# A change to a kernel

A Trainium2 kernel in Tile. Each change is traced through the code before it is run; then its result is given, and at the end why.

## The inputs

From the reference program:

~~~python
kernel_name = 'mk_adj_resnorm_d4_adj_128_71c0ae'
~~~

The reference program's inputs, by name, type and shape:

~~~text
x: float32 [16, 1024, 128]
adj: int32 [16, 1024, 1024]
L0_gnn_kernel_1: float32 [128, 256]
L0_gnn_bias_1: float32 [256]
L0_gnn_gamma_1: float32 [256]
L0_gnn_beta_1: float32 [256]
L0_gnn_kernel_2: float32 [256, 128]
L0_gnn_bias_2: float32 [128]
L0_gnn_gamma_2: float32 [128]
L0_gnn_beta_2: float32 [128]
L1_gnn_W: float32 [128, 128]
L1_gnn_b_W: float32 [128]
L1_gnn_a1: float32 [128]
L1_gnn_a2: float32 [128]
L1_gnn_b_a: float32 []
L2_gnn_a_0: float32 [128]
L2_gnn_a_1: float32 [128]
L2_gnn_a_2: float32 [128]
L2_gnn_a_3: float32 [128]
L3_gnn_a_0: float32 [128, 1]
L3_gnn_a_1: float32 [128, 1]
L3_gnn_a_2: float32 [128, 1]
L3_gnn_a_3: float32 [128, 1]
~~~

## The kernel

This version passes the check below. Parts that the changes do not touch are left out, as marked.

~~~python
from contextlib import ExitStack
import concourse.bass as bass
import concourse.tile as tile
from concourse import mybir
from concourse.masks import make_identity
from concourse._compat import with_exitstack
F32 = mybir.dt.float32
I32 = mybir.dt.int32
U8 = mybir.dt.uint8
AF = mybir.ActivationFunctionType
ALU = mybir.AluOpType
AX = mybir.AxisListType
PSUM = bass.MemoryType.PSUM
P = 128
BN_EPS = 0.001
LN_EPS = 1e-5
SLOPE = 0.2
NEG0 = -1e30
NEG = -9e15 / SLOPE
V_BIAS1, V_GAMMA1, V_BETA1, V_BIAS2, V_GAMMA2, V_BETA2, V_BW, V_A1, V_A2, V_L2, V_L3 = (
    0, 2, 4, 6, 7, 8, 9, 10, 11, 12, 16)
N_VECS = 20
BF16 = mybir.dt.bfloat16
F8 = mybir.dt.float8e4
U32 = mybir.dt.uint32
# ... lines 26 to 31 stand in the diff
    tc: tile.TileContext,
    x: bass.AP,
    adj: bass.AP,
    adjt: bass.AP,
    k1: bass.AP,
    k2: bass.AP,
    w1: bass.AP,
    vecs: bass.AP,
    b_w: bass.AP,
    b_a: bass.AP,
    out: bass.AP,
):
    nc = tc.nc
    B, N, D = x.shape
    assert D == P and N % 512 == 0
    C = N // P
    H = N // 512
    G = C // 4
    const = ctx.enter_context(tc.tile_pool(name="const", bufs=1))
    state = ctx.enter_context(tc.tile_pool(name="state", bufs=1))
    small = ctx.enter_context(tc.tile_pool(name="small", bufs=4))
    ps_big = ctx.enter_context(tc.tile_pool(name="ps_big", bufs=2, space=PSUM))
    ps_tr = ctx.enter_context(tc.tile_pool(name="ps_tr", bufs=2, space=PSUM))
    ps_acc = ctx.enter_context(tc.tile_pool(name="ps_acc", bufs=2, space=PSUM))
    ident = const.tile([P, P], F32, name="ident")
    make_identity(nc, ident)
    vec = const.tile([P, N_VECS], F32, name="vec")
    nc.sync.dma_start(vec, vecs)
# ... lines 60 to 65 left out
    bw_row = const.tile([P, D], F32, name="bw_row")
    nc.sync.dma_start(bw_row, b_w.to_broadcast([P, D]))
    ba_col = const.tile([P, 1], F32, name="ba_col")
    nc.sync.dma_start(ba_col, b_a.to_broadcast([P, 1]))
    a1_rep = const.tile([P, P], F32, name="a1_rep")
    nc.vector.tensor_copy(a1_rep, vec[:, V_A1:V_A1 + 1].to_broadcast([P, P]))
    neg_half = const.tile([P, C], F32, name="neg_half")
    nc.vector.memset(neg_half, -0.5)
    negm = const.tile([P, B * C], F32, name="negm")
    rsum = const.tile([P, B * C], F32, name="rsum")
    stats1 = const.tile([P, 2, B * H, 6], F32, name="stats1")
    stats2 = const.tile([P, B * H, 6], F32, name="stats2")
    hid = [state.tile([P, N], F32, name=f"hid{b}") for b in range(B)]
    def rsqrt(dst, var, eps, n):
        t = small.tile([P, C], F32, name="rs_t")
        nc.gpsimd.tensor_scalar(t[:, :n], var, eps, 1.0, ALU.add, ALU.mult)
        nc.gpsimd.tensor_tensor(dst, t[:, :n], neg_half[:, :n], ALU.pow)
    def transpose_to(dst, src):
        for g in range(G):
            pt = ps_tr.tile([P, 4, P], F32, name="pt")
            for k in range(4):
                c = 4 * g + k
                nc.tensor.transpose(pt[:, k, :], src[:, c * P:(c + 1) * P], ident)
            nc.scalar.copy(dst[:, 4 * g:4 * g + 4, :], pt)
    def batch_norm_affine(scale, shift, stats, bias, gamma, beta):
        mv = small.tile([P, 2], F32, name="bn_mv")
        nc.vector.bn_aggr(mv, stats)
        rstd = small.tile([P, 1], F32, name="bn_rstd")
        rsqrt(rstd, mv[:, 1:2], BN_EPS, 1)
        nc.vector.tensor_mul(scale, rstd, gamma)
        mean = small.tile([P, 1], F32, name="bn_mean")
        nc.vector.tensor_add(mean, mv[:, 0:1], bias)
        off = small.tile([P, 1], F32, name="bn_off")
        nc.vector.tensor_sub(off, bias, mean)
        nc.vector.scalar_tensor_tensor(shift, off, scale, beta, ALU.mult, ALU.add)
    with tc.tile_pool(name="l0", bufs=3) as l0, tc.tile_pool(name="wn", bufs=2) as wnp:
        def masked_logits(b, c, with_max):
            at = l0.tile([P, N], I32, name="at", bufs=4)
            nc.sync.dma_start(at, adjt[b, c * P:(c + 1) * P, :])
            pen = l0.tile([P, N], F32, name="pen", bufs=2)
            nc.vector.tensor_scalar(pen, at, 0.0, NEG0, ALU.is_equal, ALU.mult)
            lg = l0.tile([P, N], F32, name="lg")
            nc.vector.tensor_tensor(lg, at, pen, ALU.add)
            if with_max is not None:
                nc.vector.tensor_reduce(with_max, lg, AX.X, ALU.max)
            return lg
        for b in range(B):
            xn = l0.tile([P, C, D], F32, name="xn", bufs=2)
            nc.sync.dma_start(xn, x[b].rearrange("(c p) d -> p c d", p=P))
            for h in range(H):
                wn = wnp.tile([P, C, 512], F32, name="wn")
                for q in range(4):
                    c = 4 * h + q
                    col = b * C + c
                    mx = small.tile([P, 1], F32, name="mx")
                    lg = masked_logits(b, c, mx)
                    nc.vector.tensor_scalar(negm[:, col:col + 1], mx, -1.0, None, ALU.mult)
                    sm = small.tile([P, 1], F32, name="sm")
                    nc.scalar.activation(lg, lg, AF.Exp, bias=negm[:, col:col + 1], accum_out=sm)
                    rs = small.tile([P, 1], F32, name="rs")
                    nc.vector.reciprocal(rs, sm)
                    nc.vector.scalar_tensor_tensor(
                        rsum[:, col:col + 1], mx, 0.1 * NEG0, rs, ALU.is_gt, ALU.mult)
                    nc.vector.tensor_scalar(lg, lg, rsum[:, col:col + 1], None, ALU.mult)
                    transpose_to(wn[:, :, q * P:(q + 1) * P], lg)
                pz = ps_acc.tile([P, 512], F32, name="pacc")
                for i in range(C):
                    nc.tensor.matmul(pz, xn[:, i, :], wn[:, i, :], start=(i == 0), stop=(i == C - 1))
                cols = slice(h * 512, (h + 1) * 512)
                nc.vector.tensor_copy(hid[b][:, cols], pz)
                pr = ps_big.tile([P, 2, 512], F32, name="pbig")
                for s in range(2):
                    nc.tensor.matmul(pr[:, s, :], k1_sb[:, s * P:(s + 1) * P], hid[b][:, cols],
                                     start=True, stop=True)
                    nc.vector.bn_stats(stats1[:, s, b * H + h, :], pr[:, s, :])
        scale1 = const.tile([P, 2], F32, name="scale1")
        shift1 = const.tile([P, 2], F32, name="shift1")
        for s in range(2):
            batch_norm_affine(
                scale1[:, s:s + 1], shift1[:, s:s + 1], stats1[:, s].rearrange("p n k -> p (n k)"),
                vec[:, V_BIAS1 + s:V_BIAS1 + s + 1], vec[:, V_GAMMA1 + s:V_GAMMA1 + s + 1],
                vec[:, V_BETA1 + s:V_BETA1 + s + 1])
        for b in range(B):
            rbn = l0.tile([P, 2, N], F32, name="rbn", bufs=2)
            for h in range(H):
                cols = slice(h * 512, (h + 1) * 512)
                pr = ps_big.tile([P, 2, 512], F32, name="pbig")
                for s in range(2):
                    nc.tensor.matmul(pr[:, s, :], k1_sb[:, s * P:(s + 1) * P], hid[b][:, cols],
                                     start=True, stop=True)
                    nc.scalar.activation(rbn[:, s, cols], pr[:, s, :], AF.Identity,
                                         bias=shift1[:, s:s + 1], scale=scale1[:, s:s + 1])
            vn = l0.tile([P, C, D], F32, name="vn", bufs=2)
            for g in range(G):
                pv = ps_tr.tile([P, 4, P], F32, name="pt")
# ... lines 161 to 169 left out
            pp = [ps_acc.tile([P, 512], F32, name="pacc") for _ in range(H)]
# ... lines 171 to 176 left out
            for h in range(H):
                cols = slice(h * 512, (h + 1) * 512)
                nc.scalar.activation(hid[b][:, cols], pp[h], AF.Identity,
                                     bias=vec[:, V_BIAS2:V_BIAS2 + 1])
# ... lines 181 to 187 left out
    loads = ctx.enter_context(tc.tile_pool(name="loads", bufs=2))
    masks = ctx.enter_context(tc.tile_pool(name="masks", bufs=C))
    rows = ctx.enter_context(tc.tile_pool(name="rows", bufs=2))
    work = ctx.enter_context(tc.tile_pool(name="work", bufs=1))
    class Norm:
        def __init__(self):
            self.res = rows.tile([P, C, D], F32, name="res", bufs=1)
            self.mv = small.tile([P, C, 2], F32, name="ln_mv", bufs=2)
        def collect(self, c):
            st = small.tile([P, 6], F32, name="ln_st")
            nc.vector.bn_stats(st, self.res[:, c, :])
            nc.vector.bn_aggr(self.mv[:, c, :], st)
# ... lines 200 to 202 left out
            y = rows.tile([P, C, D], F32, name="xl")
# ... lines 204 to 208 left out
        norm = Norm()
        for g in range(G):
            pt = ps_tr.tile([P, 4, P], F32, name="pt")
# ... lines 212 to 218 left out
    def transposed(xl):
        xt = work.tile([P, N], F32, name="xt")
        transpose_to(xt.rearrange("p (c d) -> p c d", d=P), xl.rearrange("p c d -> p (c d)"))
        return xt
    def attention_layer(b, xin):
        xt = transposed(xin)
        ph = ps_big.tile([P, N], F32, name="pbig")
# ... lines 226 to 229 left out
        nc.scalar.activation(ht, ph, AF.Identity, bias=vec[:, V_BW:V_BW + 1])
        ps1 = ps_big.tile([P, N], F32, name="pbig")
# ... lines 232 to 234 left out
        s1 = work.tile([P, N], F32, name="s1")
        nc.scalar.copy(s1, ps1)
        ps2 = ps_tr.tile([P, 4, P], F32, name="pt")
# ... lines 238 to 242 left out
        hn = work.tile([P, C, D], F32, name="hn")
# ... lines 244 to 247 left out
        po = [ps_acc.tile([P, 512], F32, name="pacc") for _ in range(H)]
        for c in range(C):
            at = loads.tile([P, N], I32, name="adjt", bufs=3)
# ... lines 251 to 258 left out
            sm = small.tile([P, 1], F32, name="sm")
            nc.scalar.activation(e, e, AF.Exp, bias=nm, accum_out=sm)
            rs = small.tile([P, 1], F32, name="rs")
            nc.vector.reciprocal(rs, sm)
            hs = work.tile([P, D], F32, name="hs", bufs=2)
# ... lines 264 to 281 left out
    def relation_layer(xin, ms, v0):
        xt = transposed(xin)
        hw = []
        for k in range(4):
            t = work.tile([P, N], F32, name="hw", bufs=4)
            nc.scalar.mul(t, xt, vec[:, v0 + k:v0 + k + 1])
            hw.append(t)
        norm = Norm()
        def weights(c):
            e = work.tile([P, N], F32, name="e", bufs=3)
            nc.gpsimd.memset(e, NEG)
            for k in range(4):
                ps = ps_big.tile([P, N], F32, name="pbig")
                for h in range(H):
                    cols = slice(h * 512, (h + 1) * 512)
                    nc.tensor.matmul(ps[:, cols], hw[k][:, c * P:(c + 1) * P], xt[:, cols],
                                     start=True, stop=True)
                nc.vector.copy_predicated(e, ms[c][:, k, :], ps)
            nc.vector.scalar_tensor_tensor(e, e, SLOPE, e, ALU.mult, ALU.max)
            nm = small.tile([P, 1], F32, name="nm")
            nc.vector.tensor_reduce(nm, e, AX.X, ALU.max, negate=True)
            sm = small.tile([P, 1], F32, name="sm")
            nc.scalar.activation(e, e, AF.Exp, bias=nm, accum_out=sm)
            rs = small.tile([P, 1], F32, name="rs")
            nc.vector.reciprocal(rs, sm)
            return e, rs
        def combine(c, e, rs):
            et = work.tile([P, C, P], F32, name="et", bufs=2)
            transpose_to(et, e)
            po = ps_acc.tile([P, 512], F32, name="pacc")
            for m in range(C):
                nc.tensor.matmul(po[:, :D], et[:, m, :], xin[:, m, :], start=(m == 0),
                                 stop=(m == C - 1))
            nc.vector.scalar_tensor_tensor(norm.res[:, c, :], po[:, :D], rs, xin[:, c, :],
                                           ALU.mult, ALU.add)
            norm.collect(c)
        last = None
        for c in range(C):
            now = weights(c)
            if last is not None:
                combine(c - 1, *last)
            last = now
        combine(C - 1, *last)
        return norm.apply()
    for b in range(B):
        x0 = loads.tile([P, C, D], F32, name="x0")
        nc.sync.dma_start(x0, x[b].rearrange("(c p) d -> p c d", p=P))
        nc.scalar.activation(hid[b], hid[b], AF.Identity, bias=shift2, scale=scale2)
        xl = residual_of_transposed(hid[b], x0)
        xl = attention_layer(b, xl)
        ms = relation_masks(b)
        xl = relation_layer(xl, ms, V_L2)
        xl = relation_layer(xl, ms, V_L3)
        nc.gpsimd.dma_start(out[b].rearrange("(c p) d -> p c d", p=P), xl)
@with_exitstack
def fast_path(ctx, tc, x, adj, adjt, k1, k2, w1, vecs, b_w, b_a, out, bad):
    nc = tc.nc
    B, N, D = x.shape
    C = N // P
    H = N // 512
    G = C // 4
    const = ctx.enter_context(tc.tile_pool(name="fconst", bufs=1))
    small = ctx.enter_context(tc.tile_pool(name="fsmall", bufs=4))
    dram = ctx.enter_context(tc.tile_pool(name="fdram", bufs=1, space=bass.MemoryType.DRAM))
    ident = const.tile([P, P], F32, name="f_ident")
    make_identity(nc, ident)
    vec = const.tile([P, N_VECS], F32, name="f_vec")
    nc.sync.dma_start(vec, vecs)
# ... lines 350 to 353 left out
    w1a = const.tile([P, D + 1], F32, name="f_w1a")
    nc.sync.dma_start(w1a[:, :D], w1)
    bw_row = const.tile([P, D], F32, name="f_bw_row")
    nc.sync.dma_start(bw_row, b_w.to_broadcast([P, D]))
    ba_col = const.tile([P, 1], F32, name="f_ba_col")
    nc.sync.dma_start(ba_col, b_a.to_broadcast([P, 1]))
    neg_half = const.tile([P, C], F32, name="f_neg_half")
    nc.vector.memset(neg_half, -0.5)
    neg_shift = const.tile([P, 1], F32, name="f_neg_shift")
    nc.vector.memset(neg_shift, -SHIFT)
    sq_bias = const.tile([P, 1], F32, name="f_sq_bias")
    nc.vector.memset(sq_bias, -0.5)
    sums = const.tile([P, 3, B * C], F32, name="f_sums")
    squares = const.tile([P, B, C], F32, name="f_squares")
    people = dram.tile([B, P, N], F32, name="f_people")
    def rsqrt(dst, var, eps, n):
        t = small.tile([P, C], F32, name="f_rs_t")
        nc.gpsimd.tensor_scalar(t[:, :n], var, eps, 1.0, ALU.add, ALU.mult)
        nc.gpsimd.tensor_tensor(dst, t[:, :n], neg_half[:, :n], ALU.pow)
    srow = const.tile([P, B * C], F32, name="f_srow")
# ... lines 374 to 376 left out
    with tc.tile_pool(name="f_l0", bufs=2) as l0, tc.tile_pool(name="f_l0c", bufs=1) as l0c, \
            tc.tile_pool(name="f_l0p", bufs=6, space=PSUM) as l0p:
        K = D + 2
        xss, zss, zfs, yfs = [], [], [], []
        for i in range(2):
            xss.append(l0c.tile([P, C, 3, K], BF16, name=f"f_xs{i}"))
            nc.gpsimd.memset(xss[i][:, :, :, D:], 0.0)
            nc.gpsimd.memset(xss[i][:, :, 0, D:D + 1], 1.0)
            zss.append(l0c.tile([P, C, 3, K], BF16, name=f"f_zs{i}"))
            nc.gpsimd.memset(zss[i][:, :, :, D:], 0.0)
            zfs.append(l0c.tile([P, C, K], F32, name=f"f_zf{i}"))
            nc.gpsimd.memset(zfs[i][:, :, D:], 0.0)
            nc.gpsimd.memset(zfs[i][:, :, D:D + 1], 1.0)
            yfs.append(l0c.tile([P, C, K], F32, name=f"f_yf{i}"))
# ... lines 391 to 395 left out
        def gram(which, t):
            for c in range(C):
                nc.tensor.matmul(pg[:, which * K:(which + 1) * K], t[:, c, :D], t[:, c, :],
                                 start=False, stop=False)
        def split3(dst, src, n):
            rest = l0.tile([P, C, D + 1], F32, name="f_rest")
            nc.scalar.copy(dst[:, :, 0, :n], src)
            nc.vector.tensor_sub(rest[:, :, :n], src, dst[:, :, 0, :n])
            nc.scalar.copy(dst[:, :, 1, :n], rest[:, :, :n])
            nc.vector.tensor_sub(dst[:, :, 2, :n], rest[:, :, :n], dst[:, :, 1, :n])
        def load_adj(src, b, name):
            tiles = []
            for q in range(0, C, 2):
                t = l0.tile([P, 2, N], I32, name=name, bufs=6)
                nc.sync.dma_start(t, src[b, q * P:(q + 2) * P, :].rearrange("(c p) n -> p c n", p=P))
                tiles.append(t)
            return tiles
        def product(dst, tiles, moving):
            for c in range(C):
                pz = l0p.tile([P, 512], F32, name="f_pz")
                for j in range(C):
                    a8 = tiles[j // 2].bitcast(F8)
                    nc.tensor.matmul(
                        pz[:, :3 * K], a8[:, j % 2, c * 512:(c + 1) * 512:4],
                        moving[:, j].rearrange("p k d -> p (k d)"), start=(j == 0), stop=(j == C - 1))
                nc.vector.tensor_reduce(
                    dst[:, c, :D + 1], pz[:, :3 * K].rearrange("p (k d) -> p d k", k=3)[:, :D + 1, :],
                    AX.X, ALU.add)
# ... lines 424 to 427 left out
        def region(b):
            at = load_adj(adj, b, "f_at")
            xs, zs, zf = xss[b % 2], zss[b % 2], zfs[b % 2]
            if b + 1 < B:
                features(b + 1)
            zr = l0.tile([P, C, D + 1], F32, name="f_zr", bufs=1)
            for c in range(C):
                junk = l0.tile([P, N], BF16, name="f_junk", bufs=1)
                nc.scalar.activation(junk, at[c // 2][:, c % 2, :], AF.Square, bias=sq_bias,
                                     accum_out=squares[:, b, c:c + 1])
            product(zr, at, xs)
            cnt = small.tile([P, C], F32, name="f_cnt")
            nc.vector.tensor_scalar(cnt, zr[:, :, D], TINY, None, ALU.max)
            zw = l0.tile([P, C, D + 1], F32, name="f_zw", bufs=1)
            rs = zw[:, :, D]
            nc.vector.reciprocal(rs, cnt)
            rsb = zw[:, :, D:D + 1].to_broadcast([P, C, D])
            nc.vector.tensor_mul(zf[:, :, :D], zr[:, :, :D], rsb)
            nc.vector.tensor_mul(zw[:, :, :D], zf[:, :, :D], rsb)
            split3(zs, zw, D + 1)
            return zf, zs
        def spread(b, zf, zs):
            tiles = load_adj(adjt, b, "f_att")
            yf = yfs[b % 2]
            product(yf, tiles, zs)
            nc.gpsimd.tensor_copy(srow[:, b * C:(b + 1) * C], yf[:, :, D])
            nc.scalar.dma_start(people[b].rearrange("p (c d) -> p c d", d=D), yf[:, :, :D])
            gram(0, zf)
            return yf
        features(0)
        held, yf = None, None
        for b in range(B + 1):
            now = region(b) if b < B else None
            if yf is not None:
                gram(1, yf)
            yf = spread(b - 1, *held) if b else None
            held = now
# ... lines 465 to 473 stand in the diff
        nc.vector.tensor_mul(var, mean, mean)
        nc.vector.tensor_sub(var, square, var)
        rstd = small.tile([P, 1], F32, name="f_bn_rstd")
        rsqrt(rstd, var, BN_EPS, 1)
        nc.vector.tensor_mul(scale, rstd, gamma)
        off = small.tile([P, 1], F32, name="f_bn_off")
        nc.vector.tensor_mul(off, mean, scale)
        nc.vector.tensor_sub(shift, beta, off)
    def on_columns(name, *pairs):
        pt = ps_acc.tile([P, 512], F32, name="f_pacc")
        for i, (lhs, rhs) in enumerate(pairs):
            nc.tensor.matmul(pt[:, 0:1], lhs, rhs, start=(i == 0), stop=(i == len(pairs) - 1))
        dst = small.tile([P, 1], F32, name=name)
        nc.vector.tensor_copy(dst, pt[:, 0:1])
        return dst
    def on_rows(name, col):
        rep = small.tile([P, P], F32, name="f_rep")
        nc.vector.tensor_copy(rep, col.to_broadcast([P, P]))
        pt = ps_acc.tile([P, 512], F32, name="f_pacc")
        nc.tensor.matmul(pt[:, :P], rep, ident, start=True, stop=True)
        dst = const.tile([P, P], F32, name=name)
        nc.scalar.copy(dst, pt[:, :P])
        return dst
    nc.vector.tensor_scalar(grams, grams, total, None, ALU.mult)
    pt1 = ps_acc.tile([P, 512], F32, name="f_pacc")
    nc.tensor.matmul(pt1[:, :2 * D], grams[:, 0, :D], k1_sb, start=True, stop=True)
    kk = const.tile([P, 2 * D], F32, name="f_kk")
    nc.vector.tensor_tensor(kk, pt1[:, :2 * D], k1_sb, ALU.mult)
    k1t = const.tile([P, 2, P], F32, name="f_k1t")
    pk = ps_tr.tile([P, 4, P], F32, name="f_pt")
    for s in range(2):
        nc.tensor.transpose(pk[:, s, :], k1_sb[:, s * P:(s + 1) * P], ident)
    nc.scalar.copy(k1t, pk[:, 0:2, :])
# ... lines 507 to 509 left out
    for s in range(2):
        half = slice(s * P, (s + 1) * P)
        mean = on_columns("f_mean", (k1_sb[:, half], grams[:, 0, D:D + 1]))
        square = on_columns("f_square", (kk[:, half], ones[:, 0:1]))
        affine(scale1[:, s:s + 1], shift1[:, s:s + 1], mean, square,
               vec[:, V_GAMMA1 + s:V_GAMMA1 + s + 1], vec[:, V_BETA1 + s:V_BETA1 + s + 1])
        nc.vector.tensor_scalar(k2s[:, s, :], k2_sb[:, s, :], scale1[:, s:s + 1], None, ALU.mult)
    pm = ps_acc.tile([P, 512], F32, name="f_pacc")
    m = const.tile([P, D], F32, name="f_m")
    for s in range(2):
        nc.tensor.matmul(pm[:, :D], k1t[:, s, :], k2s[:, s, :], start=(s == 0), stop=(s == 1))
    nc.scalar.copy(m, pm[:, :D])
    row = on_columns("f_row", *((k2_sb[:, s, :], shift1[:, s:s + 1]) for s in range(2)))
    s2 = small.tile([P, B * C], F32, name="f_s2", bufs=1)
    ssum = small.tile([P, 2], F32, name="f_ssum")
    nc.vector.tensor_mul(s2, srow, srow)
    nc.vector.tensor_reduce(ssum[:, 0:1], srow, AX.X, ALU.add)
    nc.vector.tensor_reduce(ssum[:, 1:2], s2, AX.X, ALU.add)
    pss = ps_acc.tile([P, 512], F32, name="f_pacc")
    nc.tensor.matmul(pss[:, 0:2], ones, ssum, start=True, stop=True)
    sall = small.tile([P, 2], F32, name="f_sall")
    nc.vector.tensor_scalar(sall, pss[:, 0:2], total, None, ALU.mult)
    pt2 = ps_acc.tile([P, 512], F32, name="f_pacc")
    nc.tensor.matmul(pt2[:, :D], grams[:, 1, :D], m, start=True, stop=True)
    mm = const.tile([P, D], F32, name="f_mm")
    nc.vector.tensor_tensor(mm, pt2[:, :D], m, ALU.mult)
# ... lines 536 to 538 left out
    nc.vector.scalar_tensor_tensor(mean, row, sall[:, 0:1], mean, ALU.mult, ALU.add)
    nc.vector.tensor_scalar(cross, cross, 2.0, None, ALU.mult)
    nc.vector.scalar_tensor_tensor(cross, row, sall[:, 1:2], cross, ALU.mult, ALU.add)
    nc.vector.scalar_tensor_tensor(square, row, cross, square, ALU.mult, ALU.add)
    scale2 = const.tile([P, 1], F32, name="f_scale2")
    shift2 = const.tile([P, 1], F32, name="f_shift2")
    affine(scale2, shift2, mean, square, vec[:, V_GAMMA2:V_GAMMA2 + 1], vec[:, V_BETA2:V_BETA2 + 1])
    nc.vector.tensor_mul(row, row, scale2)
    scale2_rows = on_rows("f_scale2_rows", scale2)
    shift2_rows = on_rows("f_shift2_rows", shift2)
    row_rows = on_rows("f_row_rows", row)
    nc.vector.tensor_mul(m, m, scale2_rows)
    pw = ps_tr.tile([P, 4, P], F32, name="f_pt")
    nc.tensor.transpose(pw[:, 0, :], w1a[:, :D], ident)
    w1t = const.tile([P, P], F32, name="f_w1t")
    nc.scalar.copy(w1t, pw[:, 0, :])
    reps = const.tile([P, 2, P], F32, name="f_reps")
    nc.vector.tensor_copy(reps[:, 0, :], vec[:, V_A1:V_A1 + 1].to_broadcast([P, P]))
    nc.vector.tensor_copy(reps[:, 1, :], vec[:, V_BW:V_BW + 1].to_broadcast([P, P]))
    a12 = const.tile([P, 1], F32, name="f_a12")
    nc.vector.tensor_add(a12, vec[:, V_A1:V_A1 + 1], vec[:, V_A2:V_A2 + 1])
    pa = ps_acc.tile([P, 512], F32, name="f_pacc")
    nc.tensor.matmul(pa[:, 0:P], w1t, reps[:, 0, :], start=True, stop=True)
    wa1_rep = const.tile([P, P], F32, name="f_wa1_rep")
    nc.scalar.copy(wa1_rep, pa[:, 0:P])
    pb = ps_acc.tile([P, 512], F32, name="f_pacc")
    nc.tensor.matmul(pb[:, 0:1], w1t, vec[:, V_A2:V_A2 + 1], start=True, stop=True)
    nc.scalar.copy(w1a[:, D:D + 1], pb[:, 0:1])
    pd = ps_acc.tile([P, 512], F32, name="f_pacc")
    nc.tensor.matmul(pd[:, 0:1], reps[:, 1, :], a12, start=True, stop=True)
# ... lines 569 to 742 stand in the diff
    nc.vector.tensor_scalar(good[:, 0, :], flat, 1 / HIGH, None, ALU.is_ge)
    nc.vector.tensor_scalar(good[:, 1, :], flat, 1 / LOW, None, ALU.is_le)
    binary = const.tile([P, B * C], F32, name="f_binary")
    nc.vector.tensor_scalar(binary, squares.rearrange("p b c -> p (b c)"), 0.25 * N, None, ALU.is_equal)
    worst = const.tile([P, 2], F32, name="f_worst")
    nc.vector.tensor_reduce(worst[:, 0:1], good.rearrange("p k n -> p (k n)"), AX.X, ALU.min)
    nc.vector.tensor_reduce(worst[:, 1:2], binary, AX.X, ALU.min)
# ... lines 750 to 756 stand in the diff
    nc = tc.nc
    args = (x, adj, adjt, k1, k2, w1, vecs, b_w, b_a, out)
    with tc.tile_pool(name="flag", bufs=1) as flag:
        bad = flag.tile([1, 1], I32, name="bad")
        fast_path(tc, *args, bad)
        seen = nc.values_load(bad[0:1, 0:1], min_val=0, max_val=P)
        with tc.If(seen > 0):
            general_path(tc, *args)
def kernel(x, adj, L0_gnn_kernel_1, L0_gnn_bias_1, L0_gnn_gamma_1, L0_gnn_beta_1, L0_gnn_kernel_2,
           L0_gnn_bias_2, L0_gnn_gamma_2, L0_gnn_beta_2, L1_gnn_W, L1_gnn_b_W, L1_gnn_a1, L1_gnn_a2,
           L1_gnn_b_a, L2_gnn_a_0, L2_gnn_a_1, L2_gnn_a_2, L2_gnn_a_3, L3_gnn_a_0, L3_gnn_a_1,
           L3_gnn_a_2, L3_gnn_a_3):
    import numpy as np
    import concourse.bacc as bacc
    from concourse.bass_utils import run_bass_kernel_spmd
    vectors = [L0_gnn_bias_1, L0_gnn_gamma_1, L0_gnn_beta_1, L0_gnn_bias_2, L0_gnn_gamma_2,
               L0_gnn_beta_2, L1_gnn_b_W, L1_gnn_a1, L1_gnn_a2, L2_gnn_a_0, L2_gnn_a_1, L2_gnn_a_2,
               L2_gnn_a_3, L3_gnn_a_0, L3_gnn_a_1, L3_gnn_a_2, L3_gnn_a_3]
    vecs = np.concatenate([np.asarray(v).reshape(-1, P) for v in vectors]).T
    adj = np.asarray(adj)
    laid = {
        "x": np.asarray(x),
        "adj": adj,
        "adjt": adj.swapaxes(1, 2),
# ... lines 781 to 788 left out
    arrays, args = {}, []
    for name, a in laid.items():
        a = np.ascontiguousarray(a)
        arrays[f"in_{name}_dram"] = a
        args.append(nc.dram_tensor(f"in_{name}_dram", a.shape, mybir.dt.from_np(a.dtype),
                                   kind="ExternalInput").ap())
    args.append(nc.dram_tensor("out_0_dram", laid["x"].shape, F32, kind="ExternalOutput").ap())
    with tile.TileContext(nc) as tc:
        kernel_body(tc, *args)
    r = run_bass_kernel_spmd(nc, [arrays], core_ids=[0])
    return r.results[0]["out_0_dram"]
~~~

## The check

Each version is built for the chip and then run in the instruction-level simulator with its race detector on. The run must end, and the outputs must be finite and agree with the reference within bounds. A version can fail by a data race, a semaphore race, a deadlock, NaN or inf, wrong values, a read of memory that it has not written, or a refusal by the build. The simulator fills memory that was never written with NaN and refuses most reads of bytes that still belong to an earlier tile. Tile gives a tile its slot at its first write; tiles of one tag take their slots in the order in which the code first writes them, while other ready work may be reordered; a deadlock over slots is found when the kernel is built. The race detector takes semaphore waits and drains, with what follows from them, as order. Queue order serves between TensorE's matmuls and transposes, except in the row-tile case below; on another engine it does not order a compute instruction's write after an earlier compute instruction's read, whatever the distance. It also counts as data races, when nothing orders them, two engines on one PSUM bank and 32-partition quadrant, reads included; two matmuls from different row tiles of one tiling mode into one bank and quadrant; and two Pool instructions in which different Q7 cores both read or both write the same 16 partitions, the cores being counted from each operand's start partition. A wait on an engine's compute instruction covers its earlier compute instructions. Most reads of SBUF or PSUM bytes last written under another tensor's name are refused, padding included.

## Change 1, to the kernel above

~~~diff
--- before.py
+++ after.py
@@ -26,6 +26,90 @@
 TINY = 2.0 ** -9
 SHIFT = 40.0
 LOW, HIGH = 1e-26, 1e36
+ROWS = 5
+LANES = 2
+PE, ACT, DVE, POOL, SP = "PE", "ACT", "DVE", "POOL", "SP"
+class Plan:
+    HOP = 0.15
+    NEAR = 0.3
+    def __init__(self):
+        self.ops, self.classes, self.writer, self.readers = [], {}, {}, {}
+    def tiles(self, cls, tiles):
+        self.classes[cls] = tiles
+    def op(self, batch, engine, cost, fn, reads=(), writes=(), args=(), mods=(), take=None, late=0.0):
+        i = len(self.ops)
+        handle = ("handle", i) if take else None
+        reads = list(reads) + list(args)
+        writes = list(writes) + list(mods) + ([handle] if take else [])
+        deps = set()
+        for k in reads + writes:
+            if k in self.writer:
+                deps.add(self.writer[k])
+        for k in writes:
+            deps.update(self.readers.get(k, ()))
+        for k in reads:
+            self.readers.setdefault(k, []).append(i)
+        for k in writes:
+            self.writer[k] = i
+            self.readers[k] = []
+        deps.discard(i)
+        handles = ([handle] if take else []) + list(args) + list(mods)
+        self.ops.append((batch, engine, cost, fn, deps, take, handles, late))
+        return handle
+    def run(self):
+        n = len(self.ops)
+        users, last = [[] for _ in range(n)], {}
+        for i, op in enumerate(self.ops):
+            for d in op[4]:
+                users[d].append(i)
+            for h in op[6]:
+                last[h] = last.get(h, 0) + 1
+        waits = [len(op[4]) for op in self.ops]
+        ready = [0.0] * n
+        free = {cls: [(0.0, k) for k in range(len(t))] for cls, t in self.classes.items()}
+        where, clock, starts = {}, {}, [0.0] * n
+        pending = {}
+        for i in range(n):
+            if not waits[i]:
+                pending.setdefault(self.ops[i][1], []).append(i)
+        order = []
+        while len(order) < n:
+            best = None
+            for engine, group in pending.items():
+                for i in group:
+                    batch, _, _, _, _, take, _, _ = self.ops[i]
+                    at = max(clock.get(engine, 0.0), ready[i])
+                    if take:
+                        if not free[take]:
+                            continue
+                        at = max(at, min(free[take])[0])
+                    mark = (at // self.NEAR, batch, i)
+                    if best is None or mark < best[0]:
+                        best = (mark, at, i)
+            _, at, i = best
+            batch, engine, cost, _, _, take, handles, late = self.ops[i]
+            pending[engine].remove(i)
+            if take:
+                slot = min(free[take])
+                free[take].remove(slot)
+                where[handles[0]] = (take, slot[1])
+            end = at + cost + late
+            starts[i], clock[engine] = at, at + cost
+            order.append(i)
+            for h in handles:
+                last[h] -= 1
+                if not last[h]:
+                    cls, k = where[h]
+                    free[cls].append((end + self.HOP, k))
+            for u in users[i]:
+                waits[u] -= 1
+                hop = 0.0 if self.ops[u][1] == engine and not late else self.HOP
+                ready[u] = max(ready[u], end + hop)
+                if not waits[u]:
+                    pending.setdefault(self.ops[u][1], []).append(u)
+        for i in sorted(order, key=lambda i: starts[i]):
+            tiles = [self.classes[where[h][0]][where[h][1]] for h in self.ops[i][6]]
+            self.ops[i][3](*tiles)
 @with_exitstack
 def general_path(
     ctx: ExitStack,
@@ -465,9 +549,9 @@
         gram(1, yf)
         nc.tensor.matmul(pg[:, :2 * K], nothing[:, :P], nothing, start=False, stop=True)
         nc.scalar.copy(grams, pg[:, :2 * K].rearrange("p (k d) -> p k d", k=2))
-    ps_big = ctx.enter_context(tc.tile_pool(name="fps_big", bufs=2, space=PSUM))
-    ps_tr = ctx.enter_context(tc.tile_pool(name="fps_tr", bufs=2, space=PSUM))
-    ps_acc = ctx.enter_context(tc.tile_pool(name="fps_acc", bufs=2, space=PSUM))
+    between = ExitStack()
+    ps_tr = between.enter_context(tc.tile_pool(name="fps_tr", bufs=2, space=PSUM))
+    ps_acc = between.enter_context(tc.tile_pool(name="fps_acc", bufs=4, space=PSUM))
     total = 1.0 / (B * N)
     def affine(scale, shift, mean, square, gamma, beta):
         var = small.tile([P, 1], F32, name="f_bn_var")
@@ -569,174 +653,208 @@
     k0 = const.tile([P, 1], F32, name="f_k0")
     nc.vector.tensor_tensor(k0, pd[:, 0:1], ba_col, ALU.add)
     nc.vector.tensor_scalar(k0, k0, -0.8, None, ALU.mult)
-    loads = ctx.enter_context(tc.tile_pool(name="f_loads", bufs=1))
-    rows = ctx.enter_context(tc.tile_pool(name="f_rows", bufs=1))
-    work = ctx.enter_context(tc.tile_pool(name="f_work", bufs=2))
-    mats = ctx.enter_context(tc.tile_pool(name="f_mats", bufs=2 * C))
-    xls = [rows.tile([P, C, D + 1], F32, name=f"f_xl{i}") for i in range(4)]
-    for t in xls:
-        nc.gpsimd.memset(t[:, :, D:D + 1], 1.0)
-    def adj_rows(b, c):
-        at = loads.tile([P, N], I32, name="f_adjt", bufs=5)
-        nc.sync.dma_start(at, adjt[b, c * P:(c + 1) * P, :])
-        return at
-    class Layer:
-        def __init__(self, y):
-            self.y = y
-            self.res = work.tile([P, C, D], F32, name="f_res")
-            self.mv = small.tile([P, C, 2], F32, name="f_ln_mv")
-        def collect(self, c):
+    between.close()
+    ps_big = ctx.enter_context(tc.tile_pool(name="fps_big", bufs=1, space=PSUM))
+    ps_bank = ctx.enter_context(tc.tile_pool(name="fps_bank", bufs=1, space=PSUM))
+    lanes = ctx.enter_context(tc.tile_pool(name="f_lanes", bufs=1))
+    plan = Plan()
+    class Lane:
+        def __init__(self, i):
+            def tile(shape, name):
+                return lanes.tile(shape, F32, name=f"f_{name}_{i}")
+            self.rows = [tile([P, C, D + 1], f"rows{k}") for k in range(2)]
+            for t in self.rows:
+                nc.gpsimd.memset(t[:, :, D:D + 1], 1.0)
+            self.xt = tile([P, N], "xt")
+            self.hw = tile([P, N], "hw")
+            self.hn = tile([P, C, D], "hn")
+            self.e = [tile([P, N], f"e{k}") for k in range(2)]
+            self.mats = [tile([P, N], f"mat{c}") for c in range(C)]
+            self.mv = [tile([P, C, 2], f"mv{k}") for k in range(2)]
+            self.rstd = [tile([P, C], f"rstd{k}") for k in range(2)]
+            self.off = [tile([P, C], f"off{k}") for k in range(2)]
+            self.r = tile([P, C], "r")
+            self.sm = tile([P, C], "sm")
+    lane = [Lane(i) for i in range(LANES)]
+    plan.tiles("row", [lanes.tile([P, N], I32, name=f"f_adjt{i}") for i in range(ROWS)])
+    for cls, n in (("yn", 1), ("x0", 2), ("sr", 1)):
+        plan.tiles(cls, [lanes.tile([P, C, D], F32, name=f"f_{cls}{i}") for i in range(n)])
+    plan.tiles("big", [ps_big.tile([P, N], F32, name=f"f_pbig{i}") for i in range(2)])
+    plan.tiles("bank", [ps_bank.tile([P, 512], F32, name=f"f_pbank{i}") for i in range(4)])
+    def steps(b):
+        ln = lane[b % LANES]
+        def key(*name):
+            return (b % LANES, *name)
+        def keys(name, span):
+            return [key(name, i) for i in span]
+        def op(engine, cost, fn, reads=(), writes=(), **kw):
+            return plan.op(b, engine, cost, fn, reads, writes, **kw)
+        def fours(g):
+            return range(4 * g, 4 * g + 4)
+        def cols(g):
+            return slice(g * 512, (g + 1) * 512)
+        def adj_row(c, after):
+            return op(SP, 1.4, lambda t: nc.sync.dma_start(t, adjt[b, c * P:(c + 1) * P, :]),
+                      after, take="row", late=1.5)
+        def collect(t, v, c):
             st = small.tile([P, 6], F32, name="f_ln_st")
-            nc.vector.bn_stats(st, self.res[:, c, :])
-            nc.vector.bn_aggr(self.mv[:, c, :], st)
-        def norm(self, g):
+            nc.vector.bn_stats(st, t[:, c, :D])
+            nc.vector.bn_aggr(ln.mv[v][:, c, :], st)
+        def norm(v, g):
+            t, mv, rstd, off = ln.rows[v], ln.mv[v], ln.rstd[v], ln.off[v]
             four = slice(4 * g, 4 * g + 4)
-            rstd = small.tile([P, 4], F32, name="f_ln_rstd")
-            rsqrt(rstd, self.mv[:, four, 1], LN_EPS, 4)
-            off = small.tile([P, 4], F32, name="f_ln_off")
-            nc.vector.scalar_tensor_tensor(off, self.mv[:, four, 0], -1.0, rstd, ALU.mult, ALU.mult)
-            for k in range(4):
-                c = 4 * g + k
-                nc.scalar.activation(self.y[:, c, :D], self.res[:, c, :], AF.Identity,
-                                     bias=off[:, k:k + 1], scale=rstd[:, k:k + 1])
-    def transposed(xt, xl, g):
-        pt = ps_tr.tile([P, 4, P], F32, name="f_pt")
-        for k in range(4):
-            nc.tensor.transpose(pt[:, k, :], xl[:, 4 * g + k, :D], ident)
-        nc.scalar.copy(xt[:, g * 512:(g + 1) * 512], pt.rearrange("p k d -> p (k d)"))
-    def first_norm(b, y):
-        x0 = loads.tile([P, C, D], F32, name="f_x0")
-        nc.sync.dma_start(x0, x[b].rearrange("(c p) d -> p c d", p=P))
-        yn = loads.tile([P, C, D], F32, name="f_yn")
-        nc.sync.dma_start(yn, people[b].rearrange("p (c d) -> p c d", d=D))
-        base = loads.tile([P, C, D], F32, name="f_base")
-        nc.gpsimd.tensor_tensor(
-            base, srow[:, b * C:(b + 1) * C][:, :, None].to_broadcast([P, C, D]),
-            row_rows[:, None, :].to_broadcast([P, C, D]), ALU.mult)
-        nc.gpsimd.tensor_tensor(base, base, shift2_rows[:, None, :].to_broadcast([P, C, D]), ALU.add)
-        nc.gpsimd.tensor_tensor(base, base, x0, ALU.add)
-        yt = work.tile([P, N], F32, name="f_xt")
-        layer = Layer(y)
+            def scales():
+                neg = small.tile([P, 4], F32, name="f_ln_neg")
+                nc.gpsimd.tensor_scalar(neg, mv[:, four, 0], -1.0, 1.0, ALU.mult, ALU.mult)
+                rsqrt(rstd[:, four], mv[:, four, 1], LN_EPS, 4)
+                nc.gpsimd.tensor_tensor(off[:, four], neg, rstd[:, four], ALU.mult)
+            op(POOL, 1.9, scales, keys(f"mv{v}", fours(g)), [key(f"scale{v}", g)])
+            def scaled():
+                for c in fours(g):
+                    nc.scalar.activation(t[:, c, :D], t[:, c, :D], AF.Identity,
+                                         bias=off[:, c:c + 1], scale=rstd[:, c:c + 1])
+            op(ACT, 1.7, scaled, [key(f"scale{v}", g)], keys(f"rows{v}", fours(g)))
+        def turn(src, reads, g, **kw):
+            def fn(pt, *rest):
+                for k, c in enumerate(fours(g)):
+                    nc.tensor.transpose(pt[:, k * P:(k + 1) * P], src(c, *rest), ident)
+            return op(PE, 0.6, fn, reads, [key("xt", g)], take="bank", **kw)
+        def rows_turned(v, g):
+            return turn(lambda c: ln.rows[v][:, c, :D], keys(f"rows{v}", fours(g)), g)
+        def copied(pt, g, dst, name, scale=None):
+            def fn(t):
+                if scale is None:
+                    nc.scalar.copy(dst[:, cols(g)], t)
+                else:
+                    nc.scalar.mul(dst[:, cols(g)], t, scale)
+            op(ACT, 0.6, fn, [], [key(name, g)], args=[pt])
+        y = ln.rows[0]
+        yn = op(SP, 1.5, lambda t: nc.sync.dma_start(t, people[b].rearrange("p (c d) -> p c d", d=D)),
+                take="yn", late=2.0)
+        x0 = op(SP, 1.5, lambda t: nc.sync.dma_start(t, x[b].rearrange("(c p) d -> p c d", p=P)),
+                take="x0", late=2.0)
+        sr = op(POOL, 1.9, lambda t: nc.gpsimd.tensor_tensor(
+            t, srow[:, b * C:(b + 1) * C][:, :, None].to_broadcast([P, C, D]),
+            row_rows[:, None, :].to_broadcast([P, C, D]), ALU.mult), take="sr")
+        op(POOL, 2.4, lambda t: nc.gpsimd.tensor_tensor(
+            t, t, shift2_rows[:, None, :].to_broadcast([P, C, D]), ALU.add), mods=[x0])
+        op(POOL, 2.4, lambda t, u: nc.gpsimd.tensor_tensor(u, u, t, ALU.add), args=[sr], mods=[x0])
         for g in range(G):
-            four = slice(4 * g, 4 * g + 4)
-            transposed(yt, yn, g)
-            pt = ps_tr.tile([P, 4, P], F32, name="f_pt")
-            for k in range(4):
-                c = 4 * g + k
-                nc.tensor.matmul(pt[:, k, :], yt[:, c * P:(c + 1) * P], m, start=True, stop=True)
-            nc.vector.tensor_add(layer.res[:, four, :], pt, base[:, four, :])
-            for k in range(4):
-                layer.collect(4 * g + k)
-            layer.norm(g)
-            yield
-    def attention_layer(b, xl, y):
-        xt = work.tile([P, N], F32, name="f_xt")
-        ps1 = ps_big.tile([P, N], F32, name="f_pbig")
+            pt = turn(lambda c, t: t[:, c, :], [], g, args=[yn])
+            copied(pt, g, ln.xt, "xt")
+            def product(t, g=g):
+                for k, c in enumerate(fours(g)):
+                    nc.tensor.matmul(t[:, k * P:(k + 1) * P], ln.xt[:, c * P:(c + 1) * P], m,
+                                     start=True, stop=True)
+            pp = op(PE, 0.9, product, [key("xt", g)], take="bank")
+            def add(t, u, g=g):
+                four = slice(4 * g, 4 * g + 4)
+                nc.vector.tensor_add(y[:, four, :D], t.rearrange("p (k d) -> p k d", d=D), u[:, four, :])
+                for c in fours(g):
+                    collect(y, 0, c)
+            op(DVE, 2.6, add, [], keys("rows0", fours(g)) + keys("mv0", fours(g)), args=[pp, x0])
+            norm(0, g)
+        xl, y = ln.rows
+        u, u2, hn = ln.e[0], ln.e[1], ln.hn
+        hk = [key("hn", c // 4) for c in range(C)]
         for g in range(G):
-            transposed(xt, xl, g)
-            cols = slice(g * 512, (g + 1) * 512)
-            nc.tensor.matmul(ps1[:, cols], wa1_rep, xt[:, cols], start=True, stop=True)
-        u = work.tile([P, N], F32, name="f_u", bufs=1)
-        nc.scalar.activation(u, ps1, AF.Exp)
-        u2 = work.tile([P, N], F32, name="f_u2", bufs=1)
-        nc.scalar.activation(u2, ps1, AF.Exp, scale=SLOPE)
-        yield
-        hn = work.tile([P, C, D], F32, name="f_hn", bufs=1)
-        r = small.tile([P, C], F32, name="f_r", bufs=2)
+            copied(rows_turned(0, g), g, ln.xt, "xt")
+        def reps(t):
+            for g in range(G):
+                nc.tensor.matmul(t[:, cols(g)], wa1_rep, ln.xt[:, cols(g)], start=True, stop=True)
+        s1 = op(PE, 1.8, reps, keys("xt", range(G)), take="big")
+        op(ACT, 1.05, lambda t: nc.scalar.activation(u, t, AF.Exp), [], [key("e", 0)], args=[s1])
+        op(ACT, 1.05, lambda t: nc.scalar.activation(u2, t, AF.Exp, scale=SLOPE), [], [key("e", 1)],
+           args=[s1])
         for c0 in range(0, C, 3):
             n = min(3, C - c0)
-            ph = ps_tr.tile([P, 4, P], F32, name="f_pt")
-            phv = ph.rearrange("p k d -> p (k d)")[:, :3 * (D + 1)].rearrange("p (k d) -> p k d", k=3)
-            for k in range(n):
-                c = c0 + k
-                nc.tensor.matmul(phv[:, k, :], xt[:, c * P:(c + 1) * P], w1a, start=True, stop=True)
-            nc.vector.tensor_tensor(hn[:, c0:c0 + n, :], phv[:, :n, :D],
-                                    bw_row[:, None, :].to_broadcast([P, n, D]), ALU.add)
-            nc.scalar.activation(r[:, c0:c0 + n], phv[:, :n, D], AF.Exp, bias=k0, scale=-(1 - SLOPE))
-        yield
-        ee = []
-        sm = small.tile([P, C], F32, name="f_sm", bufs=2)
+            def view(t, n=n):
+                return t[:, :3 * (D + 1)].rearrange("p (k d) -> p k d", k=3)[:, :n, :]
+            def heads(t, c0=c0, n=n, view=view):
+                for k in range(n):
+                    nc.tensor.matmul(view(t)[:, k, :], ln.xt[:, (c0 + k) * P:(c0 + k + 1) * P], w1a,
+                                     start=True, stop=True)
+            ph = op(PE, 0.22 * n, heads, keys("xt", range(G)), take="bank")
+            op(ACT, 0.3, lambda t, c0=c0, n=n, view=view: nc.scalar.activation(
+                ln.r[:, c0:c0 + n], view(t)[:, :, D], AF.Exp, bias=k0, scale=-(1 - SLOPE)),
+                [], keys("r", range(c0, c0 + n)), args=[ph])
+            op(DVE, 0.2 * n, lambda t, c0=c0, n=n, view=view: nc.vector.tensor_tensor(
+                hn[:, c0:c0 + n, :], view(t)[:, :, :D],
+                bw_row[:, None, :].to_broadcast([P, n, D]), ALU.add),
+                [], sorted({hk[c0 + k] for k in range(n)}), args=[ph])
         rs = sums[:, 0, b * C:(b + 1) * C]
-        hs = work.tile([P, C, D], F32, name="f_hs", bufs=1)
         for c in range(C):
-            t = work.tile([P, N], F32, name="f_t")
-            nc.vector.scalar_tensor_tensor(t, u2, r[:, c:c + 1], u, ALU.mult, ALU.max)
-            e = mats.tile([P, N], F32, name="f_mat")
-            nc.vector.scalar_tensor_tensor(e, t, 1.0, adj_rows(b, c), ALU.mult, ALU.mult,
-                                           accum_out=sm[:, c:c + 1])
-            ee.append(e)
+            row = adj_row(c, [key("e", 0)] if c < 2 else [key("mat", c - 2)])
+            op(DVE, 1.3, lambda c=c: nc.vector.scalar_tensor_tensor(
+                ln.mats[c], u2, ln.r[:, c:c + 1], u, ALU.mult, ALU.max),
+                [key("e", 0), key("e", 1), key("r", c)], [key("mat", c)])
+            op(DVE, 1.35, lambda t, c=c: nc.vector.scalar_tensor_tensor(
+                ln.mats[c], ln.mats[c], 1.0, t, ALU.mult, ALU.mult, accum_out=ln.sm[:, c:c + 1]),
+                [], [key("mat", c), key("sm", c)], args=[row])
             if c % 4 == 3:
-                four = slice(c - 3, c + 1)
-                nc.vector.reciprocal(rs[:, four], sm[:, four])
-                nc.vector.tensor_mul(hs[:, four, :], hn[:, four, :],
-                                     rs[:, four, None].to_broadcast([P, 4, D]))
-            yield
-        layer = Layer(y)
+                def heads_over_sums(c=c):
+                    four = slice(c - 3, c + 1)
+                    nc.vector.reciprocal(rs[:, four], ln.sm[:, four])
+                    nc.vector.tensor_mul(hn[:, four, :], hn[:, four, :],
+                                         rs[:, four, None].to_broadcast([P, 4, D]))
+                op(DVE, 0.9, heads_over_sums, keys("sm", range(c - 3, c + 1)), [key("hn", c // 4)])
         for c in range(C):
-            po = ps_acc.tile([P, 512], F32, name="f_pacc")
-            for j in range(C):
-                nc.tensor.matmul(po[:, :D], ee[j][:, c * P:(c + 1) * P], hs[:, j, :],
-                                 start=(j == 0), stop=(j == C - 1))
-            nc.vector.scalar_tensor_tensor(layer.res[:, c, :], po[:, :D], 0.0, xl[:, c, :D],
-                                           ALU.max, ALU.add)
-            layer.collect(c)
+            def product(t, c=c):
+                for j in range(C):
+                    nc.tensor.matmul(t[:, :D], ln.mats[j][:, c * P:(c + 1) * P], hn[:, j, :],
+                                     start=(j == 0), stop=(j == C - 1))
+            po = op(PE, 1.75, product, keys("mat", range(C)) + keys("hn", range(G)), take="bank")
+            def add(t, c=c):
+                nc.vector.scalar_tensor_tensor(y[:, c, :D], t[:, :D], 0.0, xl[:, c, :D],
+                                               ALU.max, ALU.add)
+                collect(y, 1, c)
+            op(DVE, 0.75, add, [key("rows0", c)], [key("rows1", c), key("mv1", c)], args=[po])
             if c % 4 == 3:
-                layer.norm(c // 4)
-            yield
-    def relation_layer(b, which, xl, a, y):
-        xt = work.tile([P, N], F32, name="f_xt")
-        hw = work.tile([P, N], F32, name="f_hw")
-        for g in range(G):
-            transposed(xt, xl, g)
-            nc.scalar.mul(hw[:, g * 512:(g + 1) * 512], xt[:, g * 512:(g + 1) * 512], a)
-        yield
-        pm = []
-        for c in range(C):
-            ps = ps_big.tile([P, N], F32, name="f_pbig")
-            for h in range(H):
-                cols = slice(h * 512, (h + 1) * 512)
-                nc.tensor.matmul(ps[:, cols], hw[:, c * P:(c + 1) * P], xt[:, cols],
-                                 start=True, stop=True)
-            e1 = work.tile([P, N], F32, name="f_t")
-            nc.scalar.activation(e1, ps, AF.Exp, bias=neg_shift)
-            e2 = work.tile([P, N], F32, name="f_e2")
-            nc.scalar.activation(e2, ps, AF.Exp, bias=neg_shift, scale=SLOPE)
-            nc.vector.tensor_max(e1, e1, e2)
-            m_c = mats.tile([P, N], F32, name="f_mat")
-            nc.vector.tensor_mul(m_c, e1, adj_rows(b, c))
-            pm.append(m_c)
-            yield
-        layer = Layer(y)
-        rs = sums[:, which, b * C:(b + 1) * C]
-        for c in range(C):
-            po = ps_acc.tile([P, 512], F32, name="f_pacc")
-            for j in range(C):
-                nc.tensor.matmul(po[:, :D + 1], pm[j][:, c * P:(c + 1) * P], xl[:, j, :],
-                                 start=(j == 0), stop=(j == C - 1))
-            nc.vector.reciprocal(rs[:, c:c + 1], po[:, D:D + 1])
-            nc.vector.scalar_tensor_tensor(layer.res[:, c, :], po[:, :D], rs[:, c:c + 1],
-                                           xl[:, c, :D], ALU.mult, ALU.add)
-            layer.collect(c)
-            if c % 4 == 3:
-                layer.norm(c // 4)
-            yield
-    def batch(b):
-        ya, yb = xls[2 * (b % 2):2 * (b % 2) + 2]
-        yield from first_norm(b, ya)
-        yield from attention_layer(b, ya, yb)
-        yield from relation_layer(b, 1, yb, vec[:, V_L2:V_L2 + 1], ya)
-        yield from relation_layer(b, 2, ya, vec[:, V_L3:V_L3 + 1], yb)
-        nc.gpsimd.dma_start(out[b].rearrange("(c p) d -> p c d", p=P), yb[:, :, :D])
-    half = (2 + 2 + 2 * C + 2 * (1 + 2 * C)) // 2
-    active, started, steps = [], 0, 0
-    while active or started < B:
-        if started < B and steps % half == 0:
-            active.append(batch(started))
-            started += 1
-        for g in list(active):
-            if next(g, g) is g:
-                active.remove(g)
-        steps += 1
+                norm(1, c // 4)
+        for which, a in ((1, vec[:, V_L2:V_L2 + 1]), (2, vec[:, V_L3:V_L3 + 1])):
+            v = which % 2
+            xl, y = ln.rows[v], ln.rows[1 - v]
+            for g in range(G):
+                pt = rows_turned(v, g)
+                copied(pt, g, ln.xt, "xt")
+                copied(pt, g, ln.hw, "hw", a)
+            for c in range(C):
+                e, e2 = ln.mats[c], ln.e[c % 2]
+                row = adj_row(c, [key("xt", 0)] if c < 2 else [key("mat", c - 2)])
+                def scores(t, c=c):
+                    for g in range(G):
+                        nc.tensor.matmul(t[:, cols(g)], ln.hw[:, c * P:(c + 1) * P], ln.xt[:, cols(g)],
+                                         start=True, stop=True)
+                ps = op(PE, 1.75, scores, keys("hw", range(G)) + keys("xt", range(G)), take="big")
+                op(ACT, 1.1, lambda t, e=e: nc.scalar.activation(e, t, AF.Exp, bias=neg_shift),
+                   [], [key("mat", c)], args=[ps])
+                op(ACT, 1.1, lambda t, e2=e2: nc.scalar.activation(
+                    e2, t, AF.Exp, bias=neg_shift, scale=SLOPE), [], [key("e", c % 2)], args=[ps])
+                op(DVE, 1.22, lambda e=e, e2=e2: nc.vector.tensor_max(e, e, e2),
+                   [key("e", c % 2)], [key("mat", c)])
+                op(DVE, 1.22, lambda t, e=e: nc.vector.tensor_mul(e, e, t), [], [key("mat", c)],
+                   args=[row])
+            rs = sums[:, which, b * C:(b + 1) * C]
+            for c in range(C):
+                def product(t, c=c, xl=xl):
+                    for j in range(C):
+                        nc.tensor.matmul(t[:, :D + 1], ln.mats[j][:, c * P:(c + 1) * P], xl[:, j, :],
+                                         start=(j == 0), stop=(j == C - 1))
+                po = op(PE, 1.75, product, keys("mat", range(C)) + keys(f"rows{v}", range(C)), take="bank")
+                def add(t, c=c, xl=xl, y=y, rs=rs, v=v):
+                    nc.vector.reciprocal(rs[:, c:c + 1], t[:, D:D + 1])
+                    nc.vector.scalar_tensor_tensor(y[:, c, :D], t[:, :D], rs[:, c:c + 1], xl[:, c, :D],
+                                                   ALU.mult, ALU.add)
+                    collect(y, 1 - v, c)
+                op(DVE, 1.0, add, [key(f"rows{v}", c)], [key(f"rows{1 - v}", c), key(f"mv{1 - v}", c)],
+                   args=[po])
+                if c % 4 == 3:
+                    norm(1 - v, c // 4)
+        op(SP, 1.5, lambda y=y: nc.sync.dma_start(out[b].rearrange("(c p) d -> p c d", p=P), y[:, :, :D]),
+           keys(f"rows{1 - v}", range(C)), late=2.0)
+    for b in range(B):
+        steps(b)
+    plan.run()
     n = 3 * B * C
     flat = sums.rearrange("p l n -> p (l n)")
     good = const.tile([P, 2, n], F32, name="f_good")
@@ -750,7 +868,7 @@
     both = const.tile([P, 1], F32, name="f_both")
     nc.vector.tensor_mul(both, worst[:, 0:1], worst[:, 1:2])
     nc.vector.tensor_scalar(both, both, -1.0, 1.0, ALU.mult, ALU.add)
-    pf = ps_acc.tile([P, 512], F32, name="f_pacc")
+    pf = plan.classes["bank"][0]
     nc.tensor.matmul(pf[0:1, 0:1], both, ones[:, 0:1], start=True, stop=True)
     nc.vector.tensor_copy(bad, pf[0:1, 0:1])
 def kernel_body(tc, x, adj, adjt, k1, k2, w1, vecs, b_w, b_a, out):
~~~

### Trace

1. The diff in order.
   - Hunk 1 adds `ROWS`, `LANES` and class `Plan`: a host-side list scheduler that stores closures and emits them in `run()`.
   - Hunk 2 replaces three long-lived PSUM pools with `between` (`f_pt` 2 banks, `f_pacc` 4 banks).
   - Hunk 3 closes `between`. It opens `fps_big` (`f_pbig0/1`), `fps_bank` (`f_pbank0..3`) and `f_lanes`. It builds two `Lane` objects, replaces the generators by `steps(b)`, then calls `plan.run()`.
   - Hunk 4 makes `pf` the tile `plan.classes["bank"][0]`.

2. PSUM space. The matmul column slices show N = 512·H, and C = 8, H = G = 2 fit `pbig` of [P, N]. `f_pbig0/1` are 4096 B each, two banks apiece, so 4 banks. `f_pbank0..3` take 4 more. That makes 8 of 8 after `between.close()`, so it fits, and `between` itself needs 6.

3. SBUF space. One lane: rows 2·4128, xt, hw and hn 3·4096, e 2·4096, mats 8·4096, which is 61,504 B plus small vectors. Two lanes are 123,008 B. Adding 5 adjacency rows and 4 of `yn`/`x0`/`sr` (36,864 B) gives about 160 KB. The removed pools held about 168 KB (f_loads 32 KiB, f_rows 16.5 KB, f_work 56 KiB, f_mats 64 KiB). Space shrinks.

4. Does the emitted order respect the recorded dependencies? `ready[u] = max(ready[u], end + hop)` with positive costs puts each user's start after its producer's. The final `sorted(..., key=starts)` is stable. A slot is freed at `end + self.HOP` of the last-decided user. The smallest cost is 0.3, so reuse starts at least 0.45 after that user's start, more than one `NEAR` quantum, hence also after any other user's start. Emission order follows the keys.

5. Can the plan run out of slots? An adjacency row for c ≥ 2 waits on `key("mat", c - 2)`, so at most 2 are outstanding per lane, 4 of 5. The `yn`, `x0` and `sr` ops are all pending from the start and ties go to the lower batch. For banks, batch b+2 can hold two with `pp` while batch b's products are pending. Batch b+3 could hold two more only after `yn` is reloaded (1.5 + 2.0), and by about then batch b's products are pending and win ties. This is not proved impossible, but starvation looks unlikely.

6. The new hazard is deferred execution. Every `fn` runs in `plan.run()`, after `steps(b)` has returned. Which names do the closures take from the enclosing scope without a default? In `steps(b)` the candidates are `y`, `xl`, `rs`, `u`, `u2`, `hn` and `ln`. The last four are bound once, and each call of `steps` has its own `b` and `ln`.

7. `y` in the first norm. The code binds `y = ln.rows[0]` and then defines
   `def add(t, u, g=g): ... nc.vector.tensor_add(y[:, four, :D], ...)` followed by `collect(y, 0, c)`.
   Only `g` is a default; `y` is a free variable of `steps`. Later in the same function come `xl, y = ln.rows` (y = rows[1]) and, in the relation loop, `xl, y = ln.rows[v], ln.rows[1 - v]`.
   - which = 1: v = 1, so xl = rows[1] and y = rows[0].
   - which = 2: v = 0, so xl = rows[0] and y = rows[1].
   When `steps(b)` returns, `y` is `ln.rows[1]`, and that is what the first-norm `add` sees at run time. It writes `rows[1]`, not `rows[0]`, and puts the statistics of `rows[1]` into `mv[0]`.

8. What reads `rows[0]` next? `norm(0, g)` binds its own `t = ln.rows[0]` inside the call. `scaled` then issues `nc.scalar.activation(t[:, c, :D], t[:, c, :D], ...)`. For batch 0 the only earlier write to `f_rows0_0` is `nc.gpsimd.memset(t[:, :, D:D + 1], 1.0)`, the single column D. Columns 0..127 of all 8 chunks have no writer under that name. For c = 0 the activation reads 128 floats per partition that nothing has written. Those bytes are either untouched (NaN fill) or left from a released tile of the `f_l0`/`f_l0c` pools, which the simulator refuses to read. No schedule avoids this, since no such writer exists in the program.

9. `xl` and `y` in the attention `add` are also late-bound. Their final values rows[0] and rows[1] equal the intended pair from `xl, y = ln.rows`, so those closures land right. The relation `product` and `add` bind `xl=xl, y=y, rs=rs, v=v`, and the output lambda binds `y=y`.

10. `rs` in attention: `heads_over_sums(c=c)` takes `rs` from the scope, where it ends as `sums[:, 2, b*C:(b+1)*C]`. The write and read inside it agree, so `hn` still gets the right factor. But `sums[:, 0, ...]` then has no printed writer, and `flat`, compared into `good`, reads it. That is a second unwritten read, far later.

11. New operands. The Pool ops `neg`, `sr` and the `x0` adds touch SBUF only. ScalarE and VectorE evacuate the PSUM tiles, and each matmul output stays within one bank (the largest slice is 3·129 = 387 or 512 columns). `nc.vector.tensor_add` has one PSUM input and one SBUF input. `pf` reuses a written bank tile under its own name, and its matmul has `start=True`.

12. Weighing. The closure over `y` is certain and strikes in batch 0's first normalisation, ahead of the `sums[:, 0]` gap and of any conceivable bank starvation in the plan. The expected failure is the ScalarE activation reading the columns of `f_rows0_0` that were never written or still carry an earlier tile's bytes. The region probably overlaps the released first-stage pools.

Verdict before the run: it reads memory that it has not written, or goes out of bounds (chance of passing: 3 in 100).

### Result

The version read memory that it had not written, or went out of bounds.

~~~text
RuntimeError: Attempt to read data for sbuf tensor f_rows0_0_3962 (id: 426) accessed memory that's potentially conflicting with
  - f_xn_3008 (line 509, id: 319)
~~~

## Trying a fix

Step 7 names the fault, and step 8 its reader: `f_rows0_0_3962` (id 426) is `rows[0]`, and its bytes were last `f_xn_3008` (line 509, id 319). Binding `y` at the first `add` supplies the writer. Step 10's `rs` is the same slip and is bound too.

~~~diff
--- before.py
+++ after.py
@@ -748,5 +748,5 @@
                                      start=True, stop=True)
             pp = op(PE, 0.9, product, [key("xt", g)], take="bank")
-            def add(t, u, g=g):
+            def add(t, u, g=g, y=y):
                 four = slice(4 * g, 4 * g + 4)
                 nc.vector.tensor_add(y[:, four, :D], t.rearrange("p (k d) -> p k d", d=D), u[:, four, :])
@@ -793,5 +793,5 @@
                 [], [key("mat", c), key("sm", c)], args=[row])
             if c % 4 == 3:
-                def heads_over_sums(c=c):
+                def heads_over_sums(c=c, rs=rs):
                     four = slice(c - 3, c + 1)
                     nc.vector.reciprocal(rs[:, four], ln.sm[:, four])
~~~

The first `add` now fills columns 0 to 127 of `rows[0]` before `scaled` reads them, and `heads_over_sums` fills `sums[:, 0]`. The attention `add` already ends on the right pair. No tile or space is added, and `plan.run()` already ended, so no slot starved. What remains is a wrong value or a race in the new order that the first fault hid; the recorded keys look complete, so a pass is likely. Chance of passing: 88 in 100.

The patched version passed the check.

The pass confirms the two bindings together. Binding `y` cures the refused read; no run tested `rs=rs` alone, and the patched version was not run on a chip. Nothing of the change is given up, and no order is added. One fragile place remains: the attention `def add(t, c=c):` still takes `xl` and `y` from the scope, right only because the last relation layer ends on the same pair.

## Why change 1 failed

The deciding rule is Python's late binding, from the code: a free variable of a stored closure is looked up when the closure is called, and `plan.run()` calls it after `steps(b)` has returned. A default such as `y=y` keeps the value at definition. By the code a chip would be harmed too: stale bytes get normalised and the first-norm sums go to the wrong tile (not run). The old kernel passed `y` as a generator argument, and `Layer(y)` kept it.

The trace in hindsight. Step 7 decided it, with step 8 naming the read. Step 8 is false in "have no writer under that name" and "no such writer exists in the program": `scaled` writes those columns in place, and the relation `add` for which = 1 writes `rows[0]` through its bound `y=y`. Neither comes before the first `scaled` read. The result settles step 12's doubt between untouched and leftover bytes in favour of leftover ones.

Step 5's slot starvation did not stop this build. Step 12 is false in placing the fault ahead of any starvation in the plan: `run()` completes `order` before it calls any stored closure, so a starved plan would leave `best` as None and fail at `_, at, i = best` with no planned instruction emitted.

Step 3's total for the removed pools mixes units: its parts sum to 172,160 B, about 168 KiB or 172 KB, against about 160 KB, so space still shrinks. Step 10's rebinding of `rs` holds by the code, and the patched version removes it; no run showed it, and whether left-out lines fill `sums` is not shown. Step 2 inferred C = 8 from fit, not from a printed shape.

To carry over. When immediate code becomes stored closures run later, list each free variable that the enclosing function rebinds, and compare its value at the call with the one meant at definition. Then check that the tile the next step reads was still written first.
